# A change to a kernel

A Trainium2 kernel in raw Bass. Each change is traced through the code before it is run; then its result is given, and at the end why.

## The inputs

From the reference program:

~~~python
kernel_name = 'mk_prb_d1_jaxref_r8_3587d5'
~~~

The reference program's inputs, by name, type and shape:

~~~text
L0_attn_x: float32 [8, 1024, 128]
L0_attn_Wq: float32 [6, 128, 128]
L0_attn_bq: float32 [6, 128]
L0_attn_Wk: float32 [6, 128, 128]
L0_attn_bk: float32 [6, 128]
L0_attn_Wv: float32 [6, 128, 128]
L0_attn_bv: float32 [6, 128]
L0_attn_Wo: float32 [6, 128, 128]
L0_attn_bo: float32 [6, 128]
L0_attn_omega: float32 [6, 8, 8]
L0_attn_g1: float32 [6, 128]
L0_attn_be1: float32 [6, 128]
L0_attn_W1: float32 [6, 128, 512]
L0_attn_bf1: float32 [6, 512]
L0_attn_W2: float32 [6, 512, 128]
L0_attn_bf2: float32 [6, 128]
L0_attn_g2: float32 [6, 128]
L0_attn_be2: float32 [6, 128]
L0_ffn_weight_q: int8 [128, 128]
L0_ffn_weight_scale: float32 [128]
L0_ffn_bias: float32 [128]
~~~

## The kernel

This version passes the check below.

~~~python
import concourse.bass as bass
from concourse import mybir
from contextlib import ExitStack
F32 = mybir.dt.float32
BF16 = mybir.dt.bfloat16
I8 = mybir.dt.int8
I32 = mybir.dt.int32
ALU = mybir.AluOpType
ACT = mybir.ActivationFunctionType
AX_X = mybir.AxisListType.X
P = 128
L = 6
H = 16
D = 8
M = 8
FE = 2 * M
NG = 2
CH = 4
T = CH * P
HC = P // 2
NH = 2 * CH
NB = 16
U = L * NB
FIRST_DUE = 38
D1 = D + 1
FF = 512
FB = FF // P
LN_EPS = 1e-5
ATT_EPS = 1e-6
Q_EPS = 1e-6
HEAD_SCALE = D ** -0.25
SQ_SCALE = (0.5 * D ** -0.5) ** 0.5
ROUND = 12582912.0
C_ID = 0
C_CAUSAL = C_ID + P
C_STATE = C_CAUSAL + HC
C_OM = C_STATE + 4 * 2 * D1
C_SQ = C_OM + 32
C_EVEN = C_SQ + 32
C_ODD = C_EVEN + 1
C_EPS = C_ODD + 1
C_POW = C_EPS + CH
C_ALL = C_POW + CH
V_BK, V_BQ, V_G1, V_BE1, V_G2, V_BE2, V_BF1 = 0, 1, 2, 3, 4, 5, 6
V_OM = V_BF1 + FB
NV = V_OM + M
R_BV, R_G1, R_BE1, R_BF2, R_G2, R_BE2, R_BON = range(7)
NR = 7
W_Q, W_K, W_V, W_O, W_1, W_2 = 0, P, 2 * P, 3 * P, 4 * P, 4 * P + FF
W_ALL = 4 * P + 2 * FF
LOADS = 4
def build(nc, x, Wq, Wk, Wv, Wo, W1, W2, vectors, rows, bo_first, be2_last, wq_t, wscale, bias, const, out):
    x_v = x.rearrange("b (k n p) d -> (b k) p n d", n=CH, p=P)
    out_v = out.rearrange("b (k n p) d -> (b k) p n d", n=CH, p=P)
    W2_v = W2.rearrange("l (f p) n -> l p f n", p=P)
    with ExitStack() as ctx:
        def sb(name, shape, dt=F32):
            return ctx.enter_context(nc.sbuf_tensor(name, shape, dt))
        def sem(name):
            return ctx.enter_context(nc.semaphore(name))
        cst = sb("cst", [P, C_ALL])
        w = sb("w", [P, 2, W_ALL])
        r = sb("r", [P, 2, NR, P])
        bo0 = sb("bo0", [P, P])
        q_rows = sb("q_rows", [P, 3, P])
        vec = sb("vec", [P, L, NV])
        b_sq = sb("b_sq", [P, L, 2])
        om = sb("om", [P, L, 32])
        wi8 = sb("wi8", [P, P // 4], I32)
        wi = sb("wi", [P, P], BF16)
        x_tok = sb("x_tok", [P, NB, T])
        x_dim = sb("x_dim", [P, NB, T])
        xin = sb("xin", [P, 2, T])
        z0 = sb("z0", [P, T])
        qk = sb("qk", [P, 2, T])
        sq = sb("sq", [P, 2, T])
        pairs = sb("pairs", [P, 4, T])
        qf = sb("qf", [P, 2, NG, T])
        kf = sb("kf", [P, NG, T])
        qm = sb("qm", [P, NG, 2, T])
        ktok = sb("ktok", [P, NG, T])
        vbd = sb("vbd", [P, 2, CH, H, 2 * D1])
        pw = sb("pw", [P, 2, 4, T])
        cum = sb("cum", [P, 2, NH, 4 * D1])
        st = sb("st", [P, NH, NG, 8 * D1])
        rden = sb("rden", [P, 2, 2, 2 * H])
        a_tok = sb("a_tok", [P, 2, 2, P])
        a_dim = sb("a_dim", [P, T])
        t1 = sb("t1", [P, T])
        t2 = sb("t2", [P, T])
        stats = sb("stats", [P, 4, CH, 6])
        mv = sb("mv", [P, 4, CH, 2])
        vep = sb("vep", [P, 4, CH])
        rstd = sb("rstd", [P, 4, CH])
        spare = sb("spare", [P, 1])
        warm = sb("warm", [P, 1])
        z1 = sb("z1", [P, T])
        z2 = sb("z2", [P, T])
        h1 = sb("h1", [P, 2, T])
        h1_dim = sb("h1_dim", [P, T])
        relu = sb("relu", [P, FB, T])
        xe = sb("xe", [P, T])
        ze = sb("ze", [P, T])
        qe = sb("qe", [P, 2, T])
        amax = sb("amax", [P, 3, CH])
        qT = sb("qT", [P, T], BF16)
        acc = qe[:, 1, :]
        res = sb("res", [P, 2, T])
        back = xin
        X = ctx.enter_context(nc.psum_tensor("X", [P, 4, 512], F32))
        B = ctx.enter_context(nc.psum_tensor("B", [P, 512], F32))
        G = [ctx.enter_context(nc.psum_tensor(f"G{i}", [P, 512], F32)) for i in range(3)]
        ident = cst[:, C_ID:C_ID + P]
        names = """table_loaded vec_loaded const_loaded q_rows_summed heads_loaded weights_loaded rows_summed om_ready bsq_ready warmed vbd_set cum_set
            x_loaded0 x_loaded1 stats0 mv0 vep0 rstd0 z0_ready z0_transposed x0_dim x0_tok
            projected operands_ready paired0 paired1 logits_ready features_ready q_masked v_projected v_stored
            k_transposed ktok_stored scores_ready pw_ready kv_ready state_added state_ready
            attended den_ready rden_ready att_ready att_transposed adim_stored
            o_projected t1_ready stats1 mv1 vep1 rstd1 z1_ready z1_transposed h1_scaled h1_ready h1_dim_ready
            hidden_ready relu_ready ff_down t2_ready stats2 mv2 vep2 rstd2 z2_ready z2_transposed
            x_scaled x_stored xdim_stored
            xe_loaded e_stats e_mv e_vep e_rstd ze_ready amax_ready e_scale e_inverse e_scaled e_rounded e_ready
            e_transposed qT_ready e_product e_rescaled x_shifted e_summed e_stored0 e_stored1 back_loaded0 back_loaded1 out_stored wi_ready""".split()
        s = {n: sem(n) for n in names}
        class Clock:
            def __init__(self, eng):
                self.eng = eng
            def wait(self, name, u, per, k):
                if u >= 0:
                    self.eng.wait_ge(s[name], per * u + k)
            def wait_state(self, u, k):
                if u >= 0:
                    self.eng.wait_ge(s["state_added"], (2 * NH - 1) * (u // 2) + NH * (u % 2) + k)
        def state_adds(u):
            return NH - u % 2
        class Step:
            def __init__(self, i):
                def unit(lag, end=U):
                    return i + lag if 0 <= i + lag < end else None
                self.i = i
                self.pre, self.x, self.p = unit(4, NB), unit(3, NB), unit(2)
                self.f, self.a, self.b, self.c = unit(1), unit(0), unit(-1), unit(-2)
                self.d = unit(-3, U - NB)
                self.more = self.c is not None and self.c < U - NB
            def quant(self, k):
                e, off = divmod(self.i - 2 - k, 5)
                return e if off == 0 and 0 <= e < NB else None
        steps = [Step(i) for i in range(-4, U + 2)]
        due = FIRST_DUE
        for g in steps[2:]:
            if g.i > 0:
                due += 17 - 9 * (g.x is not None) - 18 * (g.quant(4) is not None) + 9 * (g.d is None)
            products = [u for u in (g.b, g.b, g.b, g.b, g.p, g.p) if u is not None]
            extra = min(max(due // 4, 0), 3 * len(products))
            due -= 4 * extra
            g.pieces = [1] * 6
            for k in range(6):
                if (g.b if k < 4 else g.p) is not None:
                    g.pieces[k] = 4 if extra >= 3 * len(products) else 2 if extra else 1
                    extra -= g.pieces[k] - 1
                    products.pop()
        freed = {"wo": ("t1_ready", 1, 1), "k": ("operands_ready", 4, 2), "q": ("operands_ready", 4, 4), "kv": ("state_added", 0, 0),
                 "ff": ("t2_ready", 1, 1), "v": ("v_stored", 2, 2), "kt0": ("ktok_stored", 2, 1),
                 "kt1": ("ktok_stored", 2, 2), "z1": ("h1_dim_ready", 1, 1), "h0": ("relu_ready", 4, 1),
                 "h1": ("relu_ready", 4, 2), "h2": ("relu_ready", 4, 3), "h3": ("relu_ready", 4, 4),
                 "z2": ("xdim_stored", 1, 1), "x0": ("x0_dim", 1, 1), "att": ("adim_stored", 1, 1),
                 "eT": ("qT_ready", 1, 1), "e": ("e_rescaled", 1, 1)}
        bank_of, tenant_before = {}, {}
        ring = []
        for g in steps:
            for what, u in (("wo", g.b), ("ff", g.c), ("k", g.p), ("z2", g.d), ("eT", g.quant(4)), ("kt0", g.f), ("kt1", g.f),
                            ("z1", g.b), ("q", g.p), ("v", g.f), ("h0", g.b), ("h1", g.b), ("e", g.quant(4)), ("h2", g.b),
                            ("kv", g.f), ("h3", g.b), ("x0", g.x), ("att", g.a)):
                if u is not None:
                    bank_of[what, u] = G[len(ring) % 3]
                    tenant_before[what, u] = ring[-3] if len(ring) > 2 else None
                    ring.append((what, u))
        block = ctx.enter_context(nc.Block())
        @block.sync
        def _(sp):
            ck = Clock(sp)
            def load_x(b):
                sp.dma_start(xin[:, b % 2, :].rearrange("p (n d) -> p n d", n=CH), x_v[b, :, :, :])\
                    .then_inc(s[f"x_loaded{b % 2}"], 16)
            def load_heads(l):
                i = l % 2
                sp.dma_start(w[:, i, W_K:W_K + P], Wk[l, :, :]).then_inc(s["heads_loaded"], 16)
                sp.dma_start(w[:, i, W_Q:W_Q + P], Wq[l, :, :]).then_inc(s["heads_loaded"], 16)
                sp.dma_start(w[:, i, W_V:W_V + P], Wv[l, :, :]).then_inc(s["heads_loaded"], 16)
            def load_layer(l):
                i = l % 2
                sp.dma_start(r[:, i, :, :].rearrange("p a b -> p (a b)"), rows[l, :, :].to_broadcast([P, NR * P]))\
                    .then_inc(s["weights_loaded"], 16)
                sp.dma_start(w[:, i, W_O:W_O + P], Wo[l, :, :]).then_inc(s["weights_loaded"], 16)
                sp.dma_start(w[:, i, W_1:W_1 + FF], W1[l, :, :]).then_inc(s["weights_loaded"], 16)
                sp.dma_start(w[:, i, W_2:W_2 + FF].rearrange("p (f n) -> p f n", f=FB), W2_v[l, :, :, :])\
                    .then_inc(s["weights_loaded"], 16)
            def blocks(t):
                return t.rearrange("p (n d) -> p n d", n=CH)
            def store_result(c):
                b = c - (U - NB)
                ck.wait("x_stored", c, 1, 1)
                ck.wait(f"back_loaded{b % 2}", b // 2, 16, 16)
                sp.dma_start(out_v[b, :, :, :], blocks(x_tok[:, b, :])).then_inc(s["out_stored"], 16)
            load_x(0)
            sp.dma_start(cst[:, :], const).then_inc(s["table_loaded"], 16)
            sp.dma_start(vec[:, :, :], vectors.rearrange("l p v -> p l v")).then_inc(s["vec_loaded"], 16)
            load_heads(0)
            load_x(1)
            sp.dma_start(bo0[:, :], bo_first.to_broadcast([P, P])).then_inc(s["const_loaded"], 16)
            load_layer(0)
            sp.dma_start(wi8[:, :], wq_t).then_inc(s["const_loaded"], 16)
            sp.dma_start(q_rows[:, 0, :], wscale.unsqueeze(0).to_broadcast([P, P])).then_inc(s["const_loaded"], 16)
            sp.dma_start(q_rows[:, 1, :], bias.unsqueeze(0).to_broadcast([P, P])).then_inc(s["const_loaded"], 16)
            sp.dma_start(q_rows[:, 2, :], be2_last.to_broadcast([P, P])).then_inc(s["const_loaded"], 16)
            for g in steps:
                if g.pre is not None and g.pre + 1 < NB and g.pre >= 1:
                    ck.wait("z0_ready", g.pre - 1, 1, 1)
                    load_x(g.pre + 1)
                if g.i == 0:
                    load_heads(1)
                    load_layer(1)
                if g.c is not None and g.c % NB == 0 and NB <= g.c < U - NB:
                    l = g.c // NB
                    ck.wait("ff_down", g.c - 1, 1, 1)
                    ck.wait("x_stored", g.c - 1, 1, 1)
                    sp.wait_ge(s["weights_loaded"], 16 * LOADS * (l + 1))
                    load_heads(l + 1)
                    load_layer(l + 1)
                e = g.quant(0)
                if e is not None:
                    ck.wait("ze_ready", e - 1, 1, 1)
                    ck.wait("x_shifted", e - 1, 1, 1)
                    sp.dma_start(blocks(xe[:, :]), x_v[e, :, :, :]).then_inc(s["xe_loaded"], 16)
                e = g.quant(6)
                if e is not None:
                    ck.wait("e_summed", e, 1, 1)
                    sp.dma_start(out_v[e, :, :, :], blocks(res[:, e % 2, :])).then_inc(s[f"e_stored{e % 2}"], 16)
                if g.b is not None and g.b >= U - NB:
                    b = g.b - (U - NB)
                    ck.wait(f"e_stored{b % 2}", b // 2, 16, 16)
                    if b >= 2:
                        ck.wait("x_stored", g.b - 2, 1, 1)
                    sp.dma_start(blocks(back[:, b % 2, :]), out_v[b, :, :, :]).then_inc(s[f"back_loaded{b % 2}"], 16)
                if g.i - 3 >= U - NB:
                    store_result(g.i - 3)
                if g.p is not None:
                    ck.wait("logits_ready", g.p - 1, 4, 4)
                    for j in range(2):
                        if j == 1 and g.b is not None:
                            ck.wait("hidden_ready", g.b, 4, 1)
                        for term in range(2):
                            src = (qk, sq)[term]
                            ck.wait("operands_ready", g.p, 4, 2 * j + term + 1)
                            for i in range(NG):
                                row = 32 * (2 * j + i) + 16 * term
                                if 2 * j + term > 0:
                                    ck.wait(f"paired{i}", g.p, 64, 32 * j + 16 * term)
                                sp.dma_start(pairs[row:row + 16, :, :], src[HC * i:HC * (i + 1), j, :])\
                                    .then_inc(s[f"paired{i}"], 16)
            store_result(U - 1)
            sp.wait_ge(s["e_stored0"], 8 * NB)
            sp.wait_ge(s["e_stored1"], 8 * NB)
            sp.wait_ge(s["out_stored"], 16 * NB)
        @block.tensor
        def _(pe):
            ck = Clock(pe)
            mm = pe.matmul
            pe.wait_ge(s["table_loaded"], 16)
            def bank(what, u):
                before = tenant_before[what, u]
                if before is not None and before[0] == "kv":
                    ck.wait_state(before[1], state_adds(before[1]))
                elif before is not None:
                    name, per, k = freed[before[0]]
                    ck.wait(name, before[1], per, k)
                return bank_of[what, u]
            def weights(u, at, n=P):
                return w[:, u // NB % 2, at:at + n]
            def wide(to, coef, src, pieces):
                n = T // pieces
                for k in range(pieces):
                    last = mm(to[:, k * n:(k + 1) * n], coef, src[:, k * n:(k + 1) * n], start=True, stop=True)
                return last
            def project(f, j, pieces):
                if f % NB == 0 and j == 0:
                    pe.wait_ge(s["heads_loaded"], 48 * (f // NB + 1))
                if j == 0:
                    if f < NB:
                        ck.wait("x0_dim", f, 1, 1)
                    else:
                        ck.wait("xdim_stored", f - NB, 1, 1)
                wide(bank("kq"[j], f), weights(f, (W_K, W_Q)[j]), x_dim[:, f % NB, :], pieces).then_inc(s["projected"], 1)
            def logits(f):
                if f == 0:
                    pe.wait_ge(s["om_ready"], L + 1)
                ck.wait("pw_ready", f - 1, 8, 8)
                for row in range(4):
                    rows4 = slice(32 * row, 32 * row + 32)
                    ck.wait(f"paired{row % 2}", f, 64, 32 * (row // 2) + 32)
                    for c in range(4):
                        last = mm(X[32 * c:32 * c + 32, row, :], om[rows4, f // NB, :], pairs[rows4, c, :], start=True, stop=True,
                                  tile_position=(32 * row, 32 * c))
                    last.then_inc(s["logits_ready"], 1)
            def values_in(f):
                to = bank("v", f)
                for n in range(CH):
                    last = mm(to[:, n * P:(n + 1) * P], x_dim[:, f % NB, n * P:(n + 1) * P], weights(f, W_V),
                              start=True, stop=True)
                last.then_inc(s["v_projected"], 1)
            def transpose_keys(f, g):
                ck.wait("features_ready", f, 4, g + 1)
                to = bank(("kt0", "kt1")[g], f)
                for n in range(CH):
                    last = pe.transpose(to[:, n * P:(n + 1) * P], kf[:, g, n * P:(n + 1) * P], ident)
                last.then_inc(s["k_transposed"], 1)
            def scores(a, m):
                if m == 0:
                    ck.wait("features_ready", a, 4, 4)
                    ck.wait("q_masked", a, 4, 4)
                for row in range(4):
                    if m:
                        ck.wait("pw_ready", a, 8, row + 1)
                rows4 = [slice(32 * row, 32 * row + 32) for row in range(4)]
                for np_ in range(2):
                    n = 2 * m + np_
                    for g in range(NG):
                        for row in range(4):
                            for h in range(2):
                                tok = slice(n * P + HC * h, n * P + HC * (h + 1))
                                at = 256 * np_ + P * g
                                last = mm(X[HC * h:HC * (h + 1), row, at:at + P].rearrange("p (v t) -> p v t", v=2),
                                          kf[rows4[row], g, tok], qm[rows4[row], g, :, tok], start=True, stop=True,
                                          tile_position=(32 * row, HC * h))
                            if np_ == 1 and g == 1:
                                last.then_inc(s["scores_ready"], 1)
            def keys_values(f):
                ck.wait("ktok_stored", f, 2, 2)
                ck.wait("v_stored", f, 2, 2)
                to = bank("kv", f)
                for n in range(CH):
                    for g in range(NG):
                        for t in range(4):
                            head = 8 * g + 2 * t
                            at = (n * NG + g) * 4 * D1
                            last = mm(to[32 * t:32 * t + 32, at:at + 4 * D1], ktok[:, g, n * P + 32 * t:n * P + 32 * t + 32],
                                      vbd[:, f % 2, n, head:head + 2, :], start=True, stop=True, tile_position=(0, 32 * t))
                last.then_inc(s["kv_ready"], 1)
            def attend_states(a, m):
                if m == 0:
                    ck.wait("state_ready", a, 1, 1)
                    ck.wait("att_ready", a - 1, 2, 2)
                else:
                    ck.wait("att_ready", a, 2, 1)
                for cp in range(2):
                    for g in range(NG):
                        for t in range(4):
                            n, i = 2 * m + t // 2, t % 2
                            tok = n * P + HC * cp + 32 * i
                            at = (cp * H + 8 * g) * D1
                            mm(B[32 * t:32 * t + 32, at:at + 8 * D1], qf[:, a % 2, g, tok:tok + 32],
                               st[:, 2 * n + cp, g, :], start=(cp == 0 and g == 0), stop=False,
                               tile_position=(0, 32 * t), skip_group_check=True)
            def attend_values(a, m):
                ck.wait("pw_ready", a, 8, 4 * m + 4)
                for head in range(H):
                    g, row, e = head // 8, head % 8 // 2, head % 2
                    for t in range(4):
                        np_, i = t // 2, t % 2
                        at = 256 * np_ + P * g + HC * e + 32 * i
                        last = mm(B[32 * t:32 * t + 32, 0:2 * H * D1].rearrange("p (c h k) -> p c h k", c=2, h=H)[:, :, head, :],
                                  pw[:, m, row, at:at + 32], vbd[:, a % 2, 2 * m + np_, head, :].rearrange("p (c k) -> p c k", c=2),
                                  start=False, stop=(head == H - 1), tile_position=(0, 32 * t), skip_group_check=True)
                last.then_inc(s["attended"], 1)
            def transpose_att(a):
                ck.wait("att_ready", a, 2, 2)
                to = bank("att", a)[:, :].rearrange("p (m n c i) -> p m n c i", m=2, n=2, c=2)
                for m in range(2):
                    for cp in range(2):
                        last = pe.transpose(to[:, m, :, cp, :], a_tok[:, m, cp, :], ident)
                last.then_inc(s["att_transposed"], 1)
            def project_out(b):
                ck.wait("adim_stored", b, 1, 1)
                if b % NB == 0:
                    pe.wait_ge(s["weights_loaded"], 16 * LOADS * (b // NB + 1))
                to = bank("wo", b)
                for n in range(CH):
                    last = mm(to[:, n * P:(n + 1) * P], a_dim[:, n * P:(n + 1) * P], weights(b, W_O), start=True, stop=True)
                last.then_inc(s["o_projected"], 1)
            def transpose_z(what, u, z, ready, done):
                ck.wait(ready, u, 1, 1)
                to = bank(what, u)
                for n in range(CH):
                    last = pe.transpose(to[:, n * P:(n + 1) * P], z[:, n * P:(n + 1) * P], ident)
                last.then_inc(s[done], 1)
            def hidden(b, k, pieces):
                if k == 0:
                    ck.wait("h1_dim_ready", b, 1, 1)
                wide(bank(("h0", "h1", "h2", "h3")[k], b), weights(b, W_1 + k * P), h1_dim[:, :], pieces).then_inc(s["hidden_ready"], 1)
            def feed_down(c, half):
                if half == 0:
                    ck.wait("relu_ready", c, 4, 4)
                    bank("ff", c)
                to = bank_of["ff", c]
                for n in (2 * half, 2 * half + 1):
                    for k in range(FB):
                        last = mm(to[:, n * P:(n + 1) * P], relu[:, k, n * P:(n + 1) * P], weights(c, W_2 + k * P),
                                  start=(k == 0), stop=(k == FB - 1))
                if half == 1:
                    last.then_inc(s["ff_down"], 1)
            def transpose_quantised(e):
                ck.wait("e_ready", e, 1, 1)
                to = bank("eT", e)
                for n in range(CH):
                    last = pe.transpose(to[:, n * P:(n + 1) * P], qe[:, 0, n * P:(n + 1) * P], ident)
                last.then_inc(s["e_transposed"], 1)
            def multiply_quantised(e):
                ck.wait("qT_ready", e, 1, 1)
                if e == 0:
                    pe.wait_ge(s["wi_ready"], 1)
                to = bank("e", e)
                for n in range(CH):
                    last = mm(to[:, n * P:(n + 1) * P], qT[:, n * P:(n + 1) * P], wi[:, :], start=True, stop=True)
                last.then_inc(s["e_product"], 1)
            for g in steps:
                e = g.quant(4)
                if g.a is not None:
                    scores(g.a, 0)
                if g.b is not None:
                    project_out(g.b)
                if g.c is not None:
                    feed_down(g.c, 0)
                if g.a is not None:
                    scores(g.a, 1)
                if g.c is not None:
                    feed_down(g.c, 1)
                if g.p is not None:
                    project(g.p, 0, g.pieces[4])
                if g.d is not None:
                    transpose_z("z2", g.d, z2, "z2_ready", "z2_transposed")
                if g.f is not None:
                    logits(g.f)
                if g.a is not None:
                    attend_states(g.a, 0)
                    attend_values(g.a, 0)
                if e is not None:
                    transpose_quantised(e)
                if g.f is not None:
                    transpose_keys(g.f, 0)
                    transpose_keys(g.f, 1)
                if g.b is not None:
                    transpose_z("z1", g.b, z1, "z1_ready", "z1_transposed")
                if g.p is not None:
                    project(g.p, 1, g.pieces[5])
                if g.a is not None:
                    attend_states(g.a, 1)
                if g.f is not None:
                    values_in(g.f)
                if g.b is not None:
                    hidden(g.b, 0, g.pieces[0])
                    hidden(g.b, 1, g.pieces[1])
                if g.a is not None:
                    attend_values(g.a, 1)
                if e is not None:
                    multiply_quantised(e)
                if g.b is not None:
                    hidden(g.b, 2, g.pieces[2])
                if g.f is not None:
                    keys_values(g.f)
                if g.b is not None:
                    hidden(g.b, 3, g.pieces[3])
                if g.x is not None:
                    transpose_z("x0", g.x, z0, "z0_ready", "z0_transposed")
                if g.a is not None:
                    transpose_att(g.a)
        @block.scalar
        def _(act):
            ck = Clock(act)
            act.wait_ge(s["table_loaded"], 16)
            act.activation(warm[:, :], cst[:, 0:1], ACT.Copy).then_inc(s["warmed"], 1)
            def operand(f, j, term):
                l = f // NB
                if f == 0 and j == 0 and term == 0:
                    act.wait_ge(s["vec_loaded"], 16)
                    act.wait_ge(s["bsq_ready"], 1)
                ck.wait("projected", f, 2, j + 1)
                for i in range(NG):
                    ck.wait(f"paired{i}", f - 1, 64, 32 * j + 16 * term + 16)
                from_bank = bank_of["kq"[j], f][:, :]
                if term == 0:
                    act.activation(qk[:, j, :], from_bank, ACT.Identity, bias=vec[:, l, V_BK + j:V_BK + j + 1])\
                        .then_inc(s["operands_ready"], 1)
                else:
                    act.activation(sq[:, j, :], from_bank, ACT.Square, bias=b_sq[:, l, j:j + 1], scale=SQ_SCALE)\
                        .then_inc(s["operands_ready"], 1)
            def features(f, i):
                dst = kf[:, i, :] if i < NG else qf[:, f % 2, i - NG, :]
                ck.wait("logits_ready", f, 4, i + 1)
                ck.wait("attended", f - 2, 2, 2)
                act.activation(dst, X[:, i, :], ACT.Exp).then_inc(s["features_ready"], 1)
            def mask_queries(f, g):
                ck.wait("features_ready", f, 4, g + 3)
                ck.wait("scores_ready", f - 1, 8, 8)
                for e in range(2):
                    act.activation(qm[:, g, e, :], qf[:, f % 2, g, :], ACT.Copy, scale=cst[:, C_EVEN + e:C_EVEN + e + 1])\
                        .then_inc(s["q_masked"], 1)
            def store_keys(f, g):
                ck.wait("k_transposed", f, 2, g + 1)
                ck.wait("kv_ready", f - 1, 1, 1)
                act.activation(ktok[:, g, :], bank_of[("kt0", "kt1")[g], f][:, :], ACT.Copy).then_inc(s["ktok_stored"], 1)
            def hide(b, k):
                ck.wait("hidden_ready", b, 4, k + 1)
                act.activation(relu[:, k, :], bank_of[("h0", "h1", "h2", "h3")[k], b][:, :], ACT.Relu,
                               bias=vec[:, b // NB, V_BF1 + k:V_BF1 + k + 1]).then_inc(s["relu_ready"], 1)
            for g in steps:
                e = g.quant(4)
                if g.p is not None:
                    operand(g.p, 0, 0)
                    operand(g.p, 0, 1)
                if g.d is not None:
                    l = g.d // NB
                    ck.wait("z2_transposed", g.d, 1, 1)
                    ck.wait("v_projected", g.d, 1, 1)
                    act.activation(x_dim[:, g.d % NB, :], bank_of["z2", g.d][:, :], ACT.Identity, bias=vec[:, l, V_BE2:V_BE2 + 1],
                                   scale=vec[:, l, V_G2:V_G2 + 1]).then_inc(s["xdim_stored"], 1)
                if g.f is not None:
                    for i in range(4):
                        features(g.f, i)
                if e is not None:
                    ck.wait("e_transposed", e, 1, 1)
                    ck.wait("e_product", e - 1, 1, 1)
                    act.activation(qT[:, :], bank_of["eT", e][:, :], ACT.Copy).then_inc(s["qT_ready"], 1)
                if g.f is not None:
                    store_keys(g.f, 0)
                    store_keys(g.f, 1)
                if g.b is not None:
                    l = g.b // NB
                    ck.wait("z1_transposed", g.b, 1, 1)
                    ck.wait("hidden_ready", g.b - 1, 4, 4)
                    act.activation(h1_dim[:, :], bank_of["z1", g.b][:, :], ACT.Identity, bias=vec[:, l, V_BE1:V_BE1 + 1],
                                   scale=vec[:, l, V_G1:V_G1 + 1]).then_inc(s["h1_dim_ready"], 1)
                if g.p is not None:
                    operand(g.p, 1, 0)
                    operand(g.p, 1, 1)
                if g.f is not None:
                    mask_queries(g.f, 0)
                if g.b is not None:
                    ck.wait("ff_down", g.b - 1, 1, 1)
                    hide(g.b, 0)
                    hide(g.b, 1)
                if g.f is not None:
                    mask_queries(g.f, 1)
                if g.b is not None:
                    hide(g.b, 2)
                    hide(g.b, 3)
                if g.x is not None:
                    ck.wait("z0_transposed", g.x, 1, 1)
                    act.activation(x_dim[:, g.x, :], bank_of["x0", g.x][:, :], ACT.Copy).then_inc(s["x0_dim"], 1)
                if g.a is not None:
                    ck.wait("att_transposed", g.a, 1, 1)
                    ck.wait("o_projected", g.a - 1, 1, 1)
                    act.activation(a_dim[:, :], bank_of["att", g.a][:, :], ACT.Copy).then_inc(s["adim_stored"], 1)
        @block.vector
        def _(dve):
            v = nc.vector
            ck = Clock(dve)
            v.memset(vbd[:, :, :, :, :].rearrange("p a n h k -> p (a n h k)"), 0.0).then_inc(s["vbd_set"], 1)
            v.memset(cum[:, 0, 0, :], 0.0).then_inc(s["cum_set"], 1)
            def norm_stats(src, i, wait_stats, s_stats, s_mv):
                for n in range(CH):
                    v.bn_stats(stats[:, i, n, :], src[:, n * P:(n + 1) * P]).then_inc(s[s_stats], 1)
                wait_stats()
                v.memset(spare[:, :], 0.0)
                for n in range(CH):
                    v.bn_aggr(mv[:, i, n, :], stats[:, i, n, :]).then_inc(s[s_mv], 1)
            def normalise(dst, src, i, signal):
                for n in range(CH):
                    last = v.tensor_scalar(dst[:, n * P:(n + 1) * P], src[:, n * P:(n + 1) * P], mv[:, i, n, 0:1],
                                           rstd[:, i, n:n + 1], ALU.subtract, ALU.mult)
                last.then_inc(s[signal], 1)
            def mask_scores(a, m):
                ck.wait("attended", a - 1, 2, m + 1)
                for row in range(4):
                    ck.wait("scores_ready", a, 8, 4 * m + row + 1)
                    v.tensor_tensor(pw[:, m, row, :].rearrange("p (a t) -> p a t", a=8),
                                    X[:, row, :].rearrange("p (a t) -> p a t", a=8),
                                    cst[:, C_CAUSAL:C_CAUSAL + HC].unsqueeze(1).to_broadcast([P, 8, HC]), ALU.mult)\
                        .then_inc(s["pw_ready"], 1)
            def add_states(a):
                ck.wait("kv_ready", a, 1, 1)
                if a == 0:
                    dve.wait_ge(s["cum_set"], 1)
                kv = bank_of["kv", a]
                for c in range(state_adds(a)):
                    ck.wait_state(a, c)
                    dst = cum[:, a % 2, c + 1, :] if c < NH - 1 else cum[:, 1, 0, :]
                    at = (c // 2) * NG * 4 * D1 + (c % 2) * D1
                    term = kv[:, at:at + NG * 4 * D1].rearrange("p (k e) -> p k e", e=2 * D1)[:, :, 0:D1] if c % 2 == 0 else \
                        kv[:, at - D1:at - D1 + NG * 4 * D1].rearrange("p (k e) -> p k e", e=2 * D1)[:, :, D1:2 * D1]
                    v.tensor_tensor(dst.rearrange("p (k e) -> p k e", e=D1), cum[:, a % 2, c, :].rearrange("p (k e) -> p k e", e=D1),
                                    term, ALU.add).then_inc(s["state_added"], 1)
            def spread_states(a):
                ck.wait_state(a, state_adds(a))
                ck.wait("attended", a - 1, 2, 2)
                src = cum[:, a % 2, :, :].rearrange("p c (g k) -> p (c g) k", g=NG)
                v.tensor_tensor(st[:, :, :, :].rearrange("p c g (t k) -> p (c g) t k", t=4),
                                src.unsqueeze(2).to_broadcast([P, NH * NG, 4, 2 * D1]),
                                cst[:, C_STATE:C_STATE + 8 * D1].rearrange("p (t k) -> p t k", t=4).unsqueeze(1)
                                .to_broadcast([P, NH * NG, 4, 2 * D1]), ALU.mult).then_inc(s["state_ready"], 1)
            def divide(a, m):
                ck.wait("attended", a, 2, m + 1)
                acc = B[:, 0:2 * H * D1].rearrange("p (h k) -> p h k", k=D1)
                v.tensor_scalar(rden[:, m, 0, :], acc[:, :, D], ATT_EPS, None, ALU.add).then_inc(s["den_ready"], 1)
                ck.wait("den_ready", a, 2, m + 1)
                v.reciprocal(rden[:, m, 1, :], rden[:, m, 0, :]).then_inc(s["rden_ready"], 1)
                ck.wait("rden_ready", a, 2, m + 1)
                ck.wait("att_transposed", a - 1, 1, 1)
                v.tensor_tensor(a_tok[:, m, :, :].rearrange("p c (h k) -> p (c h) k", k=D), acc[:, :, 0:D],
                                rden[:, m, 1, :].unsqueeze(2).to_broadcast([P, 2 * H, D]), ALU.mult).then_inc(s["att_ready"], 1)
            def add_rest(b):
                ck.wait("o_projected", b, 1, 1)
                ck.wait("z1_ready", b - 1, 1, 1)
                if b < NB:
                    ck.wait("x0_tok", b, 1, 1)
                else:
                    ck.wait("x_stored", b - NB, 1, 1)
                v.tensor_tensor(t1[:, :], bank_of["wo", b][:, :], x_tok[:, b % NB, :], ALU.add).then_inc(s["t1_ready"], 1)
            def add_hidden(c):
                ck.wait("ff_down", c, 1, 1)
                ck.wait("h1_ready", c, 1, 1)
                ck.wait("z2_ready", c - 1, 1, 1)
                v.tensor_tensor(t2[:, :], bank_of["ff", c][:, :], h1[:, c % 2, :], ALU.add).then_inc(s["t2_ready"], 1)
            def store_values(f):
                ck.wait("v_projected", f, 1, 1)
                ck.wait("attended", f - 2, 2, 2)
                if f % NB == 0:
                    dve.wait_ge(s["weights_loaded"], 16 * LOADS * (f // NB + 1))
                    dve.wait_ge(s["vbd_set"], 3)
                for c in range(2):
                    part = slice(HC * c, HC * (c + 1))
                    v.tensor_tensor(vbd[part, f % 2, :, :, c * D1:c * D1 + D],
                                    bank_of["v", f][part, :].rearrange("p (n h k) -> p n h k", n=CH, h=H),
                                    r[part, f // NB % 2, R_BV, :].rearrange("p (h k) -> p h k", h=H).unsqueeze(1)
                                    .to_broadcast([HC, CH, H, D]), ALU.add).then_inc(s["v_stored"], 1)
            def quantise_scale(e):
                ck.wait("ze_ready", e, 1, 1)
                v.tensor_reduce(amax[:, 0, :], ze[:, :].rearrange("p (n d) -> p n d", n=CH), AX_X, ALU.max,
                                apply_absolute_value=True).then_inc(s["amax_ready"], 1)
                ck.wait("amax_ready", e, 1, 1)
                v.tensor_scalar(amax[:, 1, :], amax[:, 0, :], Q_EPS, 1.0 / 127.0, ALU.max, ALU.mult).then_inc(s["e_scale"], 1)
                ck.wait("e_scale", e, 1, 1)
                v.reciprocal(amax[:, 2, :], amax[:, 1, :]).then_inc(s["e_inverse"], 1)
                ck.wait("e_inverse", e, 1, 1)
                for n in range(CH):
                    last = v.tensor_scalar(qe[:, 0, n * P:(n + 1) * P], ze[:, n * P:(n + 1) * P], amax[:, 2, n:n + 1], ROUND,
                                           ALU.mult, ALU.add)
                last.then_inc(s["e_scaled"], 1)
            def quantise_round(e):
                ck.wait("e_scaled", e, 1, 1)
                ck.wait("e_summed", e - 1, 1, 1)
                v.tensor_scalar(qe[:, 1, :], qe[:, 0, :], -ROUND, 127.0, ALU.add, ALU.min).then_inc(s["e_rounded"], 1)
                ck.wait("e_rounded", e, 1, 1)
                v.tensor_scalar(qe[:, 0, :], qe[:, 1, :], -128.0, None, ALU.max).then_inc(s["e_ready"], 1)
            def rescale(e):
                ck.wait("e_product", e, 1, 1)
                ck.wait("e_summed", e - 1, 1, 1)
                for n in range(CH):
                    last = v.scalar_tensor_tensor(acc[:, n * P:(n + 1) * P], bank_of["e", e][:, n * P:(n + 1) * P],
                                                  amax[:, 1, n:n + 1], q_rows[:, 0, :], ALU.mult, ALU.mult)
                last.then_inc(s["e_rescaled"], 1)
            dve.wait_ge(s["x_loaded0"], 16)
            norm_stats(xin[:, 0, :], 0, lambda: ck.wait("stats0", 0, 4, 4), "stats0", "mv0")
            dve.wait_ge(s["table_loaded"], 16)
            dve.wait_ge(s["vec_loaded"], 16)
            v.tensor_scalar(b_sq[:, :, :], vec[:, :, V_BK:V_BK + 2], SQ_SCALE, None, ALU.mult).then_inc(s["bsq_ready"], 1)
            for l in range(L):
                v.tensor_tensor(om[:, l, :].rearrange("p (a m) -> p a m", m=M), cst[:, C_OM:C_OM + 32].rearrange("p (a m) -> p a m", m=M),
                                vec[:, l, V_OM:V_OM + M].unsqueeze(1).to_broadcast([P, 4, M]), ALU.mult).then_inc(s["om_ready"], 1)
            dve.wait_ge(s["om_ready"], L)
            v.tensor_tensor(om[:, :, :], om[:, :, :], cst[:, C_SQ:C_SQ + 32].unsqueeze(1).to_broadcast([P, L, 32]), ALU.add)\
                .then_inc(s["om_ready"], 1)
            dve.wait_ge(s["vbd_set"], 1)
            for c in range(2):
                v.memset(vbd[HC * c:HC * (c + 1), :, :, :, :].rearrange("p a n h k -> p (a n h) k")[:, :, c * D1 + D:c * D1 + D1], 1.0)\
                    .then_inc(s["vbd_set"], 1)
            ck.wait("rstd0", 0, 1, 1)
            normalise(z0, xin[:, 0, :], 0, "z0_ready")
            for g in steps:
                if g.a is not None:
                    mask_scores(g.a, 0)
                if g.b is not None:
                    add_rest(g.b)
                if g.a is not None:
                    spread_states(g.a)
                    mask_scores(g.a, 1)
                if g.b is not None:
                    ck.wait("t1_ready", g.b, 1, 1)
                    norm_stats(t1, 1, lambda: ck.wait("stats1", g.b, 4, 4), "stats1", "mv1")
                if g.c is not None:
                    add_hidden(g.c)
                if g.b is not None:
                    ck.wait("rstd1", g.b, 1, 1)
                    ck.wait("z1_transposed", g.b - 1, 1, 1)
                    ck.wait("h1_scaled", g.b - 1, 1, 1)
                    normalise(z1, t1, 1, "z1_ready")
                if g.a is not None:
                    divide(g.a, 0)
                if g.c is not None:
                    ck.wait("t2_ready", g.c, 1, 1)
                    norm_stats(t2, 2, lambda: ck.wait("stats2", g.c, 4, 4), "stats2", "mv2")
                if g.f is not None:
                    store_values(g.f)
                if g.c is not None:
                    ck.wait("rstd2", g.c, 1, 1)
                    if g.c <= U - NB:
                        ck.wait("z2_transposed", g.c - 1, 1, 1)
                    ck.wait("x_scaled", g.c - 1, 1, 1)
                    normalise(z2, t2, 2, "z2_ready")
                if g.pre is not None and g.pre > 0:
                    dve.wait_ge(s[f"x_loaded{g.pre % 2}"], 16 * (g.pre // 2 + 1))
                    ck.wait("z0_ready", g.pre - 1, 1, 1)
                    norm_stats(xin[:, g.pre % 2, :], 0, lambda: ck.wait("stats0", g.pre, 4, 4), "stats0", "mv0")
                if g.a is not None:
                    divide(g.a, 1)
                e = g.quant(0)
                if e is not None:
                    ck.wait("xe_loaded", e, 16, 16)
                    ck.wait("ze_ready", e - 1, 1, 1)
                    norm_stats(xe, 3, lambda: ck.wait("e_stats", e, 4, 4), "e_stats", "e_mv")
                e = g.quant(2)
                if e is not None:
                    if e == 0:
                        dve.wait_ge(s["const_loaded"], 80)
                        v.tensor_copy(wi[:, :], wi8[:, :].bitcast(I8)).then_inc(s["wi_ready"], 1)
                    quantise_scale(e)
                e = g.quant(3)
                if e is not None:
                    quantise_round(e)
                e = g.quant(4)
                if e is not None:
                    rescale(e)
                if g.f is not None:
                    add_states(g.f)
        @block.gpsimd
        def _(pool):
            g_ = nc.gpsimd
            ck = Clock(pool)
            pool.wait_ge(s["table_loaded"], 16)
            eps4, pow4 = cst[:, C_EPS:C_EPS + CH], cst[:, C_POW:C_POW + CH]
            chunks = [P, CH, P]
            def by_chunk(t):
                return t.rearrange("p (n d) -> p n d", n=CH)
            def inv_std(i, signal_add, signal, wait_added):
                g_.tensor_tensor(vep[:, i, :], mv[:, i, :, 1], eps4, ALU.add).then_inc(s[signal_add], 1)
                wait_added()
                g_.tensor_tensor(rstd[:, i, :], vep[:, i, :], pow4, ALU.pow).then_inc(s[signal], 1)
            def normalise(dst, src, i, signal):
                for n in range(CH):
                    last = g_.tensor_scalar(dst[:, n * P:(n + 1) * P], src[:, n * P:(n + 1) * P], mv[:, i, n, 0:1],
                                            rstd[:, i, n:n + 1], ALU.subtract, ALU.mult)
                last.then_inc(s[signal], 1)
            for g in steps:
                if g.f is not None and g.f % NB == 0:
                    l = g.f // NB
                    pool.wait_ge(s["weights_loaded"], 16 * LOADS * (l + 1))
                    g_.tensor_tensor(r[:, l % 2, R_BE1, :], r[:, l % 2, R_BE1, :], r[:, l % 2, R_BF2, :], ALU.add)\
                        .then_inc(s["rows_summed"], 1)
                    g_.tensor_tensor(r[:, l % 2, R_BE2, :], r[:, l % 2, R_BE2, :], r[:, l % 2, R_BON, :], ALU.add)\
                        .then_inc(s["rows_summed"], 1)
                if g.b is not None:
                    l = g.b // NB
                    ck.wait("mv1", g.b, 4, 4)
                    inv_std(1, "vep1", "rstd1", lambda: ck.wait("vep1", g.b, 1, 1))
                    ck.wait("z1_ready", g.b, 1, 1)
                    pool.wait_ge(s["rows_summed"], 2 * l + 2)
                    ck.wait("t2_ready", g.b - 2, 1, 1)
                    h1_b = by_chunk(h1[:, g.b % 2, :])
                    g_.tensor_tensor(h1_b, by_chunk(z1[:, :]), r[:, l % 2, R_G1, :].unsqueeze(1).to_broadcast(chunks), ALU.mult)\
                        .then_inc(s["h1_scaled"], 1)
                    ck.wait("h1_scaled", g.b, 1, 1)
                    g_.tensor_tensor(h1_b, h1_b, r[:, l % 2, R_BE1, :].unsqueeze(1).to_broadcast(chunks), ALU.add)\
                        .then_inc(s["h1_ready"], 1)
                if g.c is not None:
                    l = g.c // NB
                    ck.wait("mv2", g.c, 4, 4)
                    inv_std(2, "vep2", "rstd2", lambda: ck.wait("vep2", g.c, 1, 1))
                    ck.wait("z2_ready", g.c, 1, 1)
                    ck.wait("t1_ready", g.c, 1, 1)
                    x_c = by_chunk(x_tok[:, g.c % NB, :])
                    g_.tensor_tensor(x_c, by_chunk(z2[:, :]), r[:, l % 2, R_G2, :].unsqueeze(1).to_broadcast(chunks), ALU.mult)\
                        .then_inc(s["x_scaled"], 1)
                    ck.wait("x_scaled", g.c, 1, 1)
                    if g.more:
                        g_.tensor_tensor(x_c, x_c, r[:, l % 2, R_BE2, :].unsqueeze(1).to_broadcast(chunks), ALU.add)\
                            .then_inc(s["x_stored"], 1)
                    else:
                        ck.wait(f"back_loaded{g.c % 2}", (g.c - (U - NB)) // 2, 16, 16)
                        g_.tensor_tensor(x_tok[:, g.c % NB, :], x_tok[:, g.c % NB, :], back[:, g.c % 2, :], ALU.add)\
                            .then_inc(s["x_stored"], 1)
                e = g.quant(1)
                if e is not None:
                    ck.wait("e_mv", e, 4, 4)
                    inv_std(3, "e_vep", "e_rstd", lambda: ck.wait("e_vep", e, 1, 1))
                    ck.wait("e_rstd", e, 1, 1)
                    ck.wait("e_scaled", e - 1, 1, 1)
                    normalise(ze, xe, 3, "ze_ready")
                    if e == 0:
                        g_.tensor_tensor(q_rows[:, 1, :], q_rows[:, 1, :], q_rows[:, 2, :], ALU.add).then_inc(s["q_rows_summed"], 1)
                        pool.wait_ge(s["q_rows_summed"], 1)
                    if e >= 2:
                        ck.wait(f"e_stored{e % 2}", e // 2 - 1, 16, 16)
                    g_.tensor_tensor(by_chunk(res[:, e % 2, :]), by_chunk(xe[:, :]), q_rows[:, 1, :].unsqueeze(1).to_broadcast(chunks),
                                     ALU.add).then_inc(s["x_shifted"], 1)
                e = g.quant(5)
                if e is not None:
                    ck.wait("e_rescaled", e, 1, 1)
                    ck.wait("x_shifted", e, 1, 1)
                    g_.tensor_tensor(res[:, e % 2, :], res[:, e % 2, :], acc[:, :], ALU.add).then_inc(s["e_summed"], 1)
                if g.pre is not None:
                    ck.wait("mv0", g.pre, 4, 4)
                    inv_std(0, "vep0", "rstd0", lambda: ck.wait("vep0", g.pre, 1, 1))
                    if g.pre > 0:
                        ck.wait("rstd0", g.pre, 1, 1)
                        ck.wait("z0_transposed", g.pre - 1, 1, 1)
                        ck.wait("x0_tok", g.pre - 1, 1, 1)
                        normalise(z0, xin[:, g.pre % 2, :], 0, "z0_ready")
                if g.pre is not None:
                    ck.wait("z0_ready", g.pre, 1, 1)
                    if g.pre == 0:
                        pool.wait_ge(s["const_loaded"], 80)
                    g_.tensor_tensor(by_chunk(x_tok[:, g.pre, :]), by_chunk(z0[:, :]), bo0[:, :].unsqueeze(1).to_broadcast(chunks),
                                     ALU.add).then_inc(s["x0_tok"], 1)
def constants(np):
    c = np.zeros((P, C_ALL), np.float32)
    p = np.arange(P)
    c[:, C_ID:C_ID + P] = np.eye(P)
    c[:, C_CAUSAL:C_CAUSAL + HC] = (p[:, None] % HC <= p[None, :HC]) / FE
    head = np.arange(8 * D1) // D1
    c[:, C_STATE:C_STATE + 8 * D1] = (p[:, None] // FE == head[None, :]) / FE
    row, feature = p % 32, np.arange(32)
    same = row[:, None] % 16 // D == feature[None, :] // FE
    sign = np.where(feature % FE < M, 1.0, -1.0)
    c[:, C_OM:C_OM + 32] = same * (row[:, None] < 16) * sign[None, :] * HEAD_SCALE
    c[:, C_SQ:C_SQ + 32] = -1.0 * same * (row[:, None] >= 16)
    c[:, C_EVEN] = p // FE % 2 == 0
    c[:, C_ODD] = p // FE % 2 == 1
    c[:, C_EPS:C_EPS + CH] = LN_EPS
    c[:, C_POW:C_POW + CH] = -0.5
    return c
def kernel(**inputs):
    import numpy as np
    import concourse.bacc as bacc
    from concourse.bass_utils import run_bass_kernel_spmd
    given = {n[8:]: np.asarray(a) for n, a in inputs.items() if n.startswith("L0_attn_")}
    order = np.arange(P).reshape(NG, 4, 16).transpose(0, 2, 1).reshape(P)
    for n in ["Wq", "Wk", "bq", "bk"]:
        given[n] = given[n][..., order]
    arrays = {f"in_{n}": np.ascontiguousarray(given[n]) for n in ["x", "Wq", "Wk", "Wv", "Wo", "W1", "W2"]}
    arrays["in_vectors"] = np.ascontiguousarray(np.concatenate(
        [given[n][:, :, None] for n in ["bk", "bq", "g1", "be1", "g2", "be2"]]
        + [given["bf1"].reshape(L, FB, P).transpose(0, 2, 1), np.tile(given["omega"], (1, H, 1))], axis=2))
    bo_next = np.concatenate([given["bo"][1:], np.zeros_like(given["bo"][:1])])
    arrays["in_rows"] = np.ascontiguousarray(np.concatenate(
        [given[n] for n in ["bv", "g1", "be1", "bf2", "g2", "be2"]] + [bo_next], axis=1)[:, None, :])
    arrays["in_bo_first"] = np.ascontiguousarray(given["bo"][0:1])
    arrays["in_be2_last"] = np.ascontiguousarray(given["be2"][L - 1:L])
    arrays["in_weight_q"] = np.ascontiguousarray(np.asarray(inputs["L0_ffn_weight_q"]).T).view(np.int32)
    arrays["in_weight_scale"] = np.ascontiguousarray(inputs["L0_ffn_weight_scale"])
    arrays["in_bias"] = np.ascontiguousarray(inputs["L0_ffn_bias"])
    arrays["const_table"] = constants(np)
    nc = bacc.Bacc("TRN2", target_bir_lowering=False, num_devices=1)
    args = [nc.dram_tensor(n, a.shape, mybir.dt.from_np(a.dtype), kind="ExternalInput").ap() for n, a in arrays.items()]
    out = nc.dram_tensor("result", arrays["in_x"].shape, F32, kind="ExternalOutput").ap()
    build(nc, *args, out)
    r = run_bass_kernel_spmd(nc, [arrays], core_ids=[0])
    return r.results[0]["result"]
~~~

## The check

Each version is built for the chip and then run in the instruction-level simulator with its race detector on. The run must end, and the outputs must be finite and agree with the reference within bounds. A version can fail by a data race, a semaphore race, a deadlock, NaN or inf, wrong values, a read of memory that it has not written, or a refusal by the build. The simulator fills memory that was never written with NaN and refuses most reads of bytes that still belong to an earlier tile. The race detector takes semaphore waits and drains, with what follows from them, as order. Queue order serves between TensorE's matmuls and transposes, except in the row-tile case below; on another engine it does not order a compute instruction's write after an earlier compute instruction's read, whatever the distance. It also counts as data races, when nothing orders them, two engines on one PSUM bank and 32-partition quadrant, reads included; two matmuls from different row tiles of one tiling mode into one bank and quadrant; and two Pool instructions in which different Q7 cores both read or both write the same 16 partitions, the cores being counted from each operand's start partition. A wait on an engine's compute instruction covers its earlier compute instructions. Most reads of SBUF or PSUM bytes last written under another tensor's name are refused, padding included.

## Change 1, to the kernel above

~~~diff
--- before.py
+++ after.py
@@ -113,7 +113,7 @@
         ident = cst[:, C_ID:C_ID + P]
         names = """table_loaded vec_loaded const_loaded q_rows_summed heads_loaded weights_loaded rows_summed om_ready bsq_ready warmed vbd_set cum_set
             x_loaded0 x_loaded1 stats0 mv0 vep0 rstd0 z0_ready z0_transposed x0_dim x0_tok
-            projected operands_ready paired0 paired1 logits_ready features_ready q_masked v_projected v_stored
+            projected operands_ready paired0 paired1 paired2 paired3 logits_ready features_ready q_masked v_projected v_stored
             k_transposed ktok_stored scores_ready pw_ready kv_ready state_added state_ready
             attended den_ready rden_ready att_ready att_transposed adim_stored
             o_projected t1_ready stats1 mv1 vep1 rstd1 z1_ready z1_transposed h1_scaled h1_ready h1_dim_ready
@@ -254,10 +254,15 @@
                             ck.wait("operands_ready", g.p, 4, 2 * j + term + 1)
                             for i in range(NG):
                                 row = 32 * (2 * j + i) + 16 * term
-                                if 2 * j + term > 0:
-                                    ck.wait(f"paired{i}", g.p, 64, 32 * j + 16 * term)
+                                if j == 0 and term == 1:
+                                    if g.a is not None and i == 0:
+                                        ck.wait("attended", g.a, 2, 1)
+                                elif j == 1 and term == 0:
+                                    ck.wait(f"paired{i}", g.p, 32, 32)
+                                elif j == 1:
+                                    ck.wait(f"paired{2 + i}", g.p, 32, 16)
                                 sp.dma_start(pairs[row:row + 16, :, :], src[HC * i:HC * (i + 1), j, :])\
-                                    .then_inc(s[f"paired{i}"], 16)
+                                    .then_inc(s[f"paired{2 * j + i}"], 16)
             store_result(U - 1)
             sp.wait_ge(s["e_stored0"], 8 * NB)
             sp.wait_ge(s["e_stored1"], 8 * NB)
@@ -297,7 +302,7 @@
                 ck.wait("pw_ready", f - 1, 8, 8)
                 for row in range(4):
                     rows4 = slice(32 * row, 32 * row + 32)
-                    ck.wait(f"paired{row % 2}", f, 64, 32 * (row // 2) + 32)
+                    ck.wait(f"paired{row}", f, 32, 32)
                     for c in range(4):
                         last = mm(X[32 * c:32 * c + 32, row, :], om[rows4, f // NB, :], pairs[rows4, c, :], start=True, stop=True,
                                   tile_position=(32 * row, 32 * c))
@@ -485,7 +490,7 @@
                     act.wait_ge(s["bsq_ready"], 1)
                 ck.wait("projected", f, 2, j + 1)
                 for i in range(NG):
-                    ck.wait(f"paired{i}", f - 1, 64, 32 * j + 16 * term + 16)
+                    ck.wait(f"paired{2 * j + i}", f - 1, 32, 32)
                 from_bank = bank_of["kq"[j], f][:, :]
                 if term == 0:
                     act.activation(qk[:, j, :], from_bank, ACT.Identity, bias=vec[:, l, V_BK + j:V_BK + j + 1])\
~~~

### Trace

1. The hunks in order.
   - Names: semaphores `paired2` and `paired3` are added.
   - SP pairing loop: the waits before each DMA into `pairs` change. For j=0 term=1 the wait on the earlier DMA goes and `attended` (2a+1) comes, once, at i=0. For j=1 term=0 the wait is `paired{i}` at 32p+32. For j=1 term=1 it is `paired{2+i}` at 32p+16. The increment moves to `paired{2*j+i}`.
   - PE `logits`: the wait becomes `paired{row}` at 32f+32.
   - ACT `operand`: the wait becomes `paired{2*j+i}` at 32(f-1)+32.

2. Names. Every entry becomes a semaphore through `s = {n: sem(n) ...}`. The list has about a hundred entries, against the 256 on the core, of which some are reserved. No memory is added, so no space sum arises.

3. Counts. Per unit, `paired{2*j+i}` gets term 0 and term 1, 16 each, so 32.
   - Unit 0: `paired0` goes 0 to 32, and the same holds for `paired1`, `paired2` and `paired3`.
   - Unit 47: 1504 to 1536. Last unit 95: 3040 to 3072.
   - The multiplier in every new wait on these names is 32, with offsets 16 or 32, which matches.

4. Two DMAs in flight on one semaphore. With j=0, terms 0 and 1 of i=0 both raise `paired0`, and term 1 no longer waits for term 0. Can any wait pass on a mixture? The skill's DMA page warns that a wait at an intermediate multiple can be met by pieces of both. The waits on `paired0` and `paired1` are SP at 32p+32, PE at 32f+32 and ACT at 32(f-1)+32. All are full unit totals, needing every increment of both DMAs. No wait asks for 32p+16 on these two. The mixture is harmless.

5. The intermediate wait that remains is `ck.wait(f"paired{2 + i}", g.p, 32, 16)` at j=1, term=1. For unit 0, i=0: only the term 0 DMA has been issued on `paired2`, so 16 is reached by it alone. The term 1 DMA is issued after that wait. For unit 47 the value before is 1504, complete because SP passed `logits_ready(g.p - 1, 4, 4)` and PE waited `paired2` at 32·46+32=1504 before row 2. The threshold 1520 is then met by one DMA only.

6. Do increments of unit p+1 interfere with waits for unit p? The first DMA of p+1 sits behind `ck.wait("logits_ready", g.p - 1, 4, 4)`, whose fourth increment follows PE's waits on all four names. SP's own waits come earlier in its queue. ACT's wait in `operand(f, j, 0)` precedes its `operands_ready` increment, and the DMA waits for that. ACT's second wait, in `operand(f, j, 1)`, is at 32f and may run beside the term 0 DMA of unit f. The value 32f was already reached and observed by ACT at term 0 on the same name, so new increments do not decide it. This closes.

7. Data in `pairs`. Rows are 32(2j+i)+16·term: j=0 gives 0, 32 (term 0) and 16, 48 (term 1); j=1 gives 64, 96, 80, 112. Concurrent DMAs touch disjoint 16-row ranges. PE row 0 reads rows 0 to 31, filled by j=0, i=0, both terms, on `paired0`. Row 1 reads 32 to 63 on `paired1`, row 2 reads 64 to 95 (j=1, i=0) on `paired2`, and row 3 reads 96 to 127 on `paired3`. The index `row` equals 2j+i in each case. The overwrite by unit p waits for `logits_ready` of p-1 at 4, so every read of the previous unit is done, and unit 0 has no earlier reader.

8. Sources `qk` and `sq`. DMAs i=0 and i=1 read partitions 0-63 and 64-127 of slot j. ACT overwrites slot j for unit f after both `paired{2j}` and `paired{2j+1}` reach 32f, meaning both terms of f-1 have landed. For f=0 `Clock.wait` skips with u=-1, and no earlier reader exists. For f=95 the threshold is 3040. Reads before writes: SP still waits `operands_ready` at 4p+2j+term+1, so the source is written first, also for i=1, which follows on the same queue.

9. Does SP's new wait on `attended` make a cycle? In step i, a=i and p=i+2. PE order is scores, project_out, feed_down, `project(p,0)`, z2, `logits(f)`, `attend_states(a,0)`, `attend_values(a,0)`. `logits(f)` with f=i+1 needs the pairs of step i-1, which SP finished before step i. `attend_values(a,0)` needs `pw_ready`, from DVE `mask_scores`, and `attend_states(a,0)` needs `state_ready` and `att_ready` of a-1. DVE before that needs nothing that SP issues after this point; loads of `xin`, weights, `xe` and `back` come at the top of SP's step. SP has passed `operands_ready` 4p+2, which ACT gives at the start of its step after `project(p,0)`, earlier on PE. ACT then goes on to z2 without needing this DMA.

10. Edges. At i=-2 and -1, `g.a` is None, so no wait occurs. At i=0 SP waits `attended` ≥ 1; g.b is None; PE reaches `attend_values(0,0)` with `state_added` from step -1. At the middle step i=45 (p=47) the wait is 91, given by `attend_values(45,0)`. At the last, i=93, p=95, the wait is 187. PE may already have moved on to the next increment; all come in order from one engine, so the wait is still met first by the right one.

11. ACT's stronger waits as a cycle. At step i, `operand(p,0,0)` needs both j=0 DMAs of p-1, issued by SP in step i-1, the term 1 ones after `attended(i-1)`. ACT has issued all of its step i-1 work by then, and PE in step i-1 needs only that from ACT. `operand(p,1,0)` needs `paired2` and `paired3` of p-1, which SP issues after `hidden_ready(i-2)`'s first increment, PE work of step i-1. PE there needs `h1_dim_ready` and bank releases from step i-1 or before, none from ACT's step i. No loop forms.

12. Order lost with the removed waits: SP's old waits on term 0 served intermediate thresholds that no longer exist. No tensor but `pairs`, `qk` and `sq` is reached by these DMAs, and PE awaits the final ones in `logits(95)`, so nothing is left in flight unobserved.

13. Weighing. The riskiest new access is the pair of overlapping j=0 DMAs sharing `paired0` or `paired1`. It is closed by `ck.wait(f"paired{row}", f, 32, 32)` and the matching full-count waits of ACT and SP. The added `attended` wait forms no cycle. The forecast is that the version passes.

Verdict before the run: it passes the check (chance of passing: 94 in 100).

### Result

The version passed the check.

## Why change 1 passed

A near version failed with a semaphore race:

~~~text
SemaphoreRace: Activation (I-37650) waits for semaphore $124 paired0 >= 16, which can be met by SP (I-73) (incremented it to 16) and also by SP (I-73) (incremented it to 16), SP (I-76) (incremented it to 32), SP (I-80) (incremented it to 48): on hardware the wait may pass after either.
~~~

From that version to this one:

~~~diff
--- before.py
+++ after.py
@@ -114,5 +114,5 @@
         names = """table_loaded vec_loaded const_loaded q_rows_summed heads_loaded weights_loaded rows_summed om_ready bsq_ready warmed vbd_set cum_set
             x_loaded0 x_loaded1 stats0 mv0 vep0 rstd0 z0_ready z0_transposed x0_dim x0_tok
-            projected operands_ready paired0 paired1 logits_ready features_ready q_masked v_projected v_stored
+            projected operands_ready paired0 paired1 paired2 paired3 logits_ready features_ready q_masked v_projected v_stored
             k_transposed ktok_stored scores_ready pw_ready kv_ready state_added state_ready
             attended den_ready rden_ready att_ready att_transposed adim_stored
@@ -258,8 +258,10 @@
                                     if g.a is not None and i == 0:
                                         ck.wait("attended", g.a, 2, 1)
+                                elif j == 1 and term == 0:
+                                    ck.wait(f"paired{i}", g.p, 32, 32)
                                 elif j == 1:
-                                    ck.wait(f"paired{i}", g.p, 64, 32 * j + 16 * term)
+                                    ck.wait(f"paired{2 + i}", g.p, 32, 16)
                                 sp.dma_start(pairs[row:row + 16, :, :], src[HC * i:HC * (i + 1), j, :])\
-                                    .then_inc(s[f"paired{i}"], 16)
+                                    .then_inc(s[f"paired{2 * j + i}"], 16)
             store_result(U - 1)
             sp.wait_ge(s["e_stored0"], 8 * NB)
@@ -301,5 +303,5 @@
                 for row in range(4):
                     rows4 = slice(32 * row, 32 * row + 32)
-                    ck.wait(f"paired{row % 2}", f, 64, 32 * (row // 2) + 32)
+                    ck.wait(f"paired{row}", f, 32, 32)
                     for c in range(4):
                         last = mm(X[32 * c:32 * c + 32, row, :], om[rows4, f // NB, :], pairs[rows4, c, :], start=True, stop=True,
@@ -489,5 +491,5 @@
                 ck.wait("projected", f, 2, j + 1)
                 for i in range(NG):
-                    ck.wait(f"paired{i}", f - 1, 64, 32 * j + 16 * term + 16)
+                    ck.wait(f"paired{2 * j + i}", f - 1, 32, 32)
                 from_bank = bank_of["kq"[j], f][:, :]
                 if term == 0:
~~~

The easiest place to break is j=0. SP no longer waits for the term 0 DMA before it issues the term 1 DMA of one `i`, so both may be in flight on `paired0` (or `paired1`).

The near version had the same overlap but kept ACT's wait at `64, 32 * j + 16 * term + 16`. For unit 1, j=0, term=0 that is 16. The message says `paired0 >= 16` can be met by I-73 alone, or with I-76 and I-80 also counted. These are likely the term 0, term 1 and j=1 term 0 DMAs of unit 0. The DMA page gives the chip's reason: each DMA's 16 arrives piecemeal from up to 16 engines, so pieces of two DMAs can reach 16 before the first has landed. ACT could then overwrite `qk` while it is being read.

Here ACT waits `ck.wait(f"paired{2 * j + i}", f - 1, 32, 32)`, the whole total of both DMAs on that name. PE waits `ck.wait(f"paired{row}", f, 32, 32)`, and SP waits 32p+32 before j=1. The only partial threshold is `ck.wait(f"paired{2 + i}", g.p, 32, 16)`, reached while just one DMA of the unit has been issued on that name. The next unit's first DMA comes after `logits_ready` of the last one, hence after PE has seen all four totals.

The trace in hindsight. The forecast was right. Step 4 decided it: on `paired0` and `paired1` every wait needs the unit's full 32. Steps 5 and 6 close the one partial threshold and the crossing into the next unit.

Step 11 is false in "needs both j=0 DMAs of p-1": ACT waits for `paired0` and `paired1` at 32p, two DMAs each, so four. The cycle argument is unharmed.

The pass settles for the checker the open doubts of steps 9 and 11: the added `attended` wait and ACT's stronger waits close no cycle. It does not settle the chip. No step rested on left-out lines.

To carry over. When a wait between two DMAs that share a semaphore is removed, check every waiter on that name: each threshold must be the total of all DMAs that can be in flight, or each DMA that it does not count must be ordered after the wait or after the increments that the wait counts.
